# A change to a kernel

A Trainium2 kernel in raw Bass. Each change is traced through the code before it is run; then its result is given, and at the end why.

## The inputs

From the reference program:

~~~python
kernel_name = 'mk_xattn_ffn_d1_seqx_r4_7722c1'
~~~

The reference program's inputs, by name, type and shape:

~~~text
x: float32 [32, 128, 256]
ctx_512: float32 [32, 128, 128]
L0_xattn_Wq: float32 [256, 256]
L0_xattn_bq: float32 [256]
L0_xattn_Wk: float32 [128, 256]
L0_xattn_bk: float32 [256]
L0_xattn_Wv: float32 [128, 256]
L0_xattn_bv: float32 [256]
L0_xattn_Wo: float32 [256, 256]
L0_xattn_bo: float32 [256]
L0_ffn_router_w: float32 [256, 8]
L0_ffn_router_b: float32 [8]
L0_ffn_routed_w1: float32 [8, 256, 128]
L0_ffn_routed_w3: float32 [8, 256, 128]
L0_ffn_routed_w2: float32 [8, 128, 256]
L0_ffn_shared_w1: float32 [2, 256, 128]
L0_ffn_shared_w3: float32 [2, 256, 128]
L0_ffn_shared_w2: float32 [2, 128, 256]
~~~

## The kernel

This version passes the check below. Parts that the changes do not touch are left out, as marked.

~~~python
from contextlib import ExitStack
import concourse.bass as bass
from concourse import mybir
F32 = mybir.dt.float32
F32R = mybir.dt.float32r
BF16 = mybir.dt.bfloat16
ALU = mybir.AluOpType
ACT = mybir.ActivationFunctionType
AX = mybir.AxisListType
NB, T, D = 32, 128, 256
DC = 128
H, DK = 16, 16
E_SH, E_RT, HID = 2, 8, 128
NE = E_SH + E_RT
B = 4
G = NB // B
TG = B * T
C = D // 128
HC = 128 // DK
NQ = H // 4
EPS = 1e-5
PARTS = 3
Q_PART = [0, 1, 2, 0, 1, 0]
K_PART = [2, 1, 0, 1, 0, 0]
RUNS = [[(0, 3, 0), (3, 2, 0), (5, 1, 0)], [(0, 3, 0), (3, 2, 1), (5, 1, 2)]]
KD = len(Q_PART) * DK
KM = KD + PARTS
VW = 32
WQ = 0
WK = WQ + C * D
WV = WK + D
WO = WV + D
ATT_W = WO + C * D
RW = ATT_W
W1 = ATT_W
W3 = W1 + NE * C * HID
W2 = W3 + NE * C * HID
ALL_W = W2 + NE * D
FFN_W = NE * C * HID
STAGE_COLS = [(0, ATT_W), (W1, W3), (W3, W2), (W2, ALL_W)]
STAGE_COUNT = [5 * 16, 9 * 16, 13 * 16, 15 * 16]
FRONT = 9
XT0, XT1, CT, Q0, Q1, K0, K1, V01, V23 = range(FRONT)
FRONT_PE = {(4, 0): XT0, (4, 3): XT1, (5, 1): CT, (5, 3): Q0, (6, 0): Q1, (6, 1): K0, (6, 3): K1, (9, 0): V01}
SPLIT_T = {(4, 0): 0, (4, 3): 1, (5, 1): 2}
FIRST_PART = {(5, 3): 0, (6, 0): 1, (6, 1): 2, (6, 4): 3}
OTHER_PARTS = {(6, -1): 0, (6, 2): 1, (6, 3): 2, (7, -1): 3}
TAKE_V = {(9, 0): 0}
V23_SLOT = 1
XN_SLOT = 3
TURN = 8
SPARE_Y = 6
S_SLOT, NMT_SLOT, ST_SLOT, WO_SLOT, XN2_SLOT = 0, 1, 2, 3, 4
LIGHT = (0, 1)
RES_SLOT = 4
CHOOSE = {(0, 1): 0, (0, 2): 1, (1, 1): 2, (1, 2): 3, (1, 3): 4, (2, 1): 5, (2, 2): 6}
STATS = {2: (0, 1, 2, 3)}
def build(nc, x, ctx_in, Wq, bq, Wk, bk, Wv, bv, Wo, bo, rw, rb, rw1, rw3, rw2, sw1, sw3, sw2,
          ident_in, before_in, out):
    with ExitStack() as stack:
        def sb(name, shape, dt=F32):
            return stack.enter_context(nc.sbuf_tensor(name, shape, dt))
        def pb(name, shape=(128, 512), dt=F32):
            return stack.enter_context(nc.psum_tensor(name, list(shape), dt))
        def sem(name):
            return stack.enter_context(nc.semaphore(name))
# ... lines 67 to 88 left out
        parts = sb("parts", [128, 2, PARTS, C, TG], BF16)
        q_stack = sb("q_stack", [128, H, TG], BF16)
        k_stack = sb("k_stack", [128, H, TG], BF16)
# ... lines 92 to 97 left out
        hid_hi = [sb(f"hid_hi{i}", [128, TG], F32R) for i in range(2)]
        hid_lo = [sb(f"hid_lo{i}", [128, TG], F32R) for i in range(2)]
        y_gated = sb("y_gated", [128, 2, 2, D])
# ... lines 101 to 127 left out
        before = sb("before", [128, E_RT, E_RT])
# ... lines 129 to 135 left out
        misc = [pb("misc0"), pb("misc1")]
# ... lines 137 to 140 left out
        y_bank = pb("y_bank")
        front_bank = [s_bank, s_bank, s_bank, s_bank, st_bank[0], st_bank[1], s_bank, st_bank[0], st_bank[1]]
        turn_bank = [misc[0], s_bank]
        parts_dram = nc.dram_tensor("parts_dram", [2, C, HC, PARTS, DK, TG], BF16, kind="Internal").ap()
# ... lines 145 to 149 left out
        const_ready = sem("const_ready")
        pool_const = sem("pool_const")
        ident_in_done = sem("ident_in_done")
        x_loaded = sem("x_loaded")
# ... lines 154 to 156 left out
        xn01_ready = sem("xn01_ready")
        xn23_ready = sem("xn23_ready")
        res_ready = sem("res_ready")
        front_full = sem("front_full")
        front_hi = sem("front_hi")
        front_lo = sem("front_lo")
        proj_ready = sem("proj_ready")
        part1_ready = sem("part1_ready")
        rest_ready = sem("rest_ready")
        part2_ready = sem("part2_ready")
        part3_ready = sem("part3_ready")
        v_ready = sem("v_ready")
        parts_out = sem("parts_out")
        stack_in = sem("stack_in")
        s_full = sem("s_full")
        s_max = sem("s_max")
        nm_ready = sem("nm_ready")
        nmT_full = sem("nmT_full")
        nmT_ready = sem("nmT_ready")
        nm_in = [sem(f"nm_in{b}") for b in range(B)]
        st_full = [sem(f"st_full{i}") for i in range(2)]
        exp_done = [sem(f"exp_done{i}") for i in range(2)]
# ... lines 179 to 207 left out
        y_full = sem("y_full")
        y_taken = sem("y_taken")
        y01_taken = sem("y01_taken")
        acc01_done = sem("acc01_done")
# ... lines 212 to 216 left out
        DVE_LN = 9
        DVE_ATT = 6 * B
        DVE_FFN = 6
        Y_USES = 2 * NE
        CONST_DMAS = 6
        def wait_if(eng, g, semaphore, value):
            if not (isinstance(g, int) and g == 0):
                eng.wait_ge(semaphore, value)
        def score_bank(b, q):
            return st_bank[q // 2] if b < 2 and q % 2 else s_bank
        def y_of(s, b):
            bank = y_bank if b < 2 or 0 < s < SPARE_Y else misc[1] if s else misc[0]
            return bank[:, (b % 2) * D:(b % 2 + 1) * D]
        def wait_if_counted(eng, gf, s, semaphore, value):
            if not (isinstance(gf, int) and gf == 0 and s == 1):
                eng.wait_ge(semaphore, value)
        def in_slot(g, s, first):
            return s - first if g is not None and 0 <= s - first < B else None
        def in_groups(eng, body):
            body(0, None, None)
            body(1, 0, None)
            body(2, 1, 0)
            with eng.Fori(2, G - 1) as g:
                body(g + 1, g, g - 1)
            body(None, G - 1, G - 2)
            body(None, None, G - 1)
        def before_slot(gf, s):
            if gf is None or (isinstance(gf, int) and gf == 0 and s == 0):
                return None
            return (s - 1) % NE, gf * NE + s - 1
        def y01_count(gf, s):
            return gf * (2 * len(LIGHT)) + (0 if s else -2)
        block = stack.enter_context(nc.Block())
        @block.sync
        def _(sp):
            def rep(ap_1d, n):
                return ap_1d.rearrange("(a n) -> a n", a=1).broadcast_to([128, n])
            def load_x(first):
                sp.dma_start(x_in[:], x[bass.ds(first, B)].rearrange("b p d -> p b d")).then_inc(x_loaded, 16)
            def load_c(first):
                sp.dma_start(c_in[:], ctx_in[bass.ds(first, B)].rearrange("b p d -> p b d")).then_inc(c_loaded, 16)
            def store(g, first):
                sp.wait_ge(acc01_done, (g + 1) * (NE * 2))
                sp.wait_ge(acc23_done, (g + 1) * (NE * 2))
                sp.dma_start(out[bass.ds(first, B)].rearrange("b p d -> p b d"), finished[:]).then_inc(out_done, 16)
            def load_stage(n):
                sp.wait_ge(stage_hi, n)
                sp.wait_ge(stage_lo, n)
                shared, routed, width = ((sw1, rw1, C * HID), (sw3, rw3, C * HID), (sw2, rw2, D))[n - 1]
                for src, lo, hi in ((shared, 0, E_SH), (routed, E_SH, NE)):
                    dst = stage[:, lo * width:hi * width]
                    if n < 3:
                        for c in range(C):
                            sp.dma_start(dst.rearrange("p (e c h) -> p e c h", c=C, h=HID)[:, :, c, :],
                                         src[:, c * 128:(c + 1) * 128, :].rearrange("e p h -> p e h")).then_inc(stage_in, 16)
                    else:
                        sp.dma_start(dst.rearrange("p (e d) -> p e d", d=D),
                                     src.rearrange("e h d -> h e d")).then_inc(stage_in, 16)
# ... lines 275 to 290 left out
            def body(gl, ga, gf):
                if gl is not None:
                    load_from = gl * B if isinstance(gl, int) else sp.snap(gl * B)
                if gf is not None:
                    store_to = (gf - 1) * B if isinstance(gf, int) else sp.snap((gf - 1) * B)
                if gl is not None and not (isinstance(gl, int) and gl == 0):
                    sp.wait_ge(res_ready, gl * B)
                    load_x(load_from)
                    sp.wait_ge(front_full, (gl - 1) * FRONT + CT + 1)
                    load_c(load_from)
                if gf is not None and not (isinstance(gf, int) and gf == 0):
                    store(gf - 1, store_to)
                if isinstance(ga, int) and ga == 0:
                    load_stage(2)
                for s in range(NE):
                    b = in_slot(ga, s, NMT_SLOT)
                    if b is not None:
                        sp.wait_ge(nmT_ready, ga * B + b + 1)
                        for part in range(PARTS):
                            sp.dma_start(q_stack[KD + part:KD + part + 1, :, b * T:(b + 1) * T],
                                         neg_maxT[part * H:(part + 1) * H, b, :]).then_inc(nm_in[b], 16)
                if isinstance(ga, int) and ga == 0:
                    load_stage(3)
                if gl is not None:
                    for n in range(4):
                        side, m = divmod(n, 2)
                        for part, ready in enumerate((part1_ready, part2_ready, part3_ready)):
                            sp.wait_ge(ready, gl * 4 + n + 1)
                            sp.dma_start(parts_dram[side, m, :, (part, PARTS - 1 - part)[side]],
                                         parts[:, side, part, m, :]).then_inc(parts_out, 16)
                        sp.wait_ge(parts_out, (gl * 4 + n + 1) * (PARTS * 16))
                        for block, count, first in RUNS[side]:
                            dst = (q_stack, k_stack)[side][block * DK:(block + count) * DK, m * HC:(m + 1) * HC, :]
                            sp.dma_start(dst, parts_dram[side, m, :, first:first + count].rearrange(
                                "h s d t -> (s d) h t")).then_inc(stack_in, 16)
            in_groups(sp, body)
            store(G - 1, (G - 1) * B)
            sp.wait_ge(out_done, G * 16)
        @block.gpsimd
        def _(pool):
            pool.memset(minus_half[:], -0.5).then_inc(pool_const, 1)
            pool.wait_ge(pool_const, 1)
            pool.memset(v_aug[:, :, :, DK:VW], 1.0).then_inc(pool_const, 1)
            pool.wait_ge(pool_const, 2)
            pool.memset(neg_max[:], 0.0).then_inc(pool_const, 1)
            pool.wait_ge(pool_const, 3)
            pool.memset(k_stack[KD:128, :, :], 1.0).then_inc(pool_const, 1)
            pool.wait_ge(pool_const, 4)
            def accumulate(gf, s):
                e, count = before_slot(gf, s)
                for b in range(B) if s in LIGHT else (2, 3):
                    done, n = (acc01_done, b) if b < 2 else (acc23_done, b - 2)
                    if b < 2:
                        pool.wait_ge(y01_taken, y01_count(gf, s) + n + 1)
                    else:
                        pool.wait_ge(y_taken, count * 2 + n + 1)
                    wait_if_counted(pool, gf, s, done, count * 2 + n)
                    y = y_gated[:, e % 2, n, :] if b >= 2 else prob[s][:, n * D:(n + 1) * D]
                    pool.tensor_tensor((finished if e == NE - 1 else acc)[:, b, :], y,
                                       (x2 if e == 0 else acc)[:, b, :], ALU.add).then_inc(done, 1)
            def body(gl, ga, gf):
                for s in range(NE):
                    if gl is not None and s == XN_SLOT:
                        wait_if(pool, gl, part3_ready, gl * 4)
                        if gf is not None:
                            wait_if(pool, gf, out_done, gf * 16)
                        pool.wait_ge(dve_ln, (gl + 1) * DVE_LN)
                        pool.wait_ge(var_ready, gl + 1)
                        pool.tensor_tensor(rstd[:], var_eps[:], minus_half[:], ALU.pow).then_inc(rstd_ready, 1)
                        pool.wait_ge(pool_const, 4)
                        pool.wait_ge(rstd_ready, gl + 1)
                        for b in (2, 3):
                            pool.tensor_scalar(xn[:, b, :], x_in[:, b, :], mean[:, b:b + 1], rstd[:, b:b + 1],
                                               ALU.subtract, ALU.mult).then_inc(xn23_ready, 1)
                    b = in_slot(ga, s, XN2_SLOT)
                    if b is not None:
                        pool.wait_ge(var2_ready, ga * B + b + 1)
                        pool.tensor_tensor(rstd2[:, b:b + 1], var_eps2[:, b:b + 1], minus_half[:, 0:1],
                                           ALU.pow).then_inc(rstd2_ready, 1)
                    for q in range(-1, NQ + 1):
                        if q == 1 and gf is not None:
                            pool.wait_ge(hid_hi_done, gf * NE + s + 1)
                            pool.tensor_tensor(hid_lo[s % 2][:], hidden[s % 2], hid_hi[s % 2][:].bitcast(F32),
                                               ALU.subtract).then_inc(hid_lo_done, 1)
                        if gl is not None and (s, q) in OTHER_PARTS:
                            n = OTHER_PARTS[s, q]
                            side, m = divmod(n, 2)
                            pool.wait_ge(part2_ready, gl * 4 + n + 1)
                            wait_if(pool, gl, parts_out, gl * (4 * PARTS * 16))
                            pool.tensor_tensor(parts[:, side, 2, m, :], proj[:, n % 2, :], parts[:, side, 1, m, :],
                                               ALU.subtract).then_inc(part3_ready, 1)
                    if gf is not None and s == 0:
                        pool.wait_ge(pairs_ready, gf * 2 + 1)
                        pool.tensor_tensor(pair_eq[:], pair_eq[:], before[:].unsqueeze(1).broadcast_to(
                            [128, B, E_RT, E_RT]), ALU.mult).then_inc(pair_before, 1)
                        pool.wait_ge(pair_before, gf * 2 + 1)
                        pool.wait_ge(pairs_ready, gf * 2 + 2)
                        pool.tensor_tensor(pair_gt[:], pair_gt[:], pair_eq[:], ALU.add).then_inc(pair_before, 1)
                    if before_slot(gf, s):
                        if s == 0 and ga is not None:
                            pool.wait_ge(part3_ready, (ga + 1) * 4)
                        accumulate(gf, s)
                    b = s - RES_SLOT
                    if gl is not None and 0 <= b < B:
                        if isinstance(gl, int) and gl == 0 and b == 0:
                            pool.wait_ge(consts_in, CONST_DMAS * 16)
                        if ga is not None:
                            pool.wait_ge(x2_ready, ga * B + b + 1)
                        pool.tensor_tensor(x_res[:, b, :], x_in[:, b, :], bo_rep[:], ALU.add).then_inc(res_ready, 1)
            in_groups(pool, body)
            pool.wait_ge(out_done, (G - 1) * 16)
            accumulate(G, 0)
        @block.scalar
        def _(act):
            def split_stage(n):
                act.wait_ge(stage_in, STAGE_COUNT[n])
                lo, hi = STAGE_COLS[n]
                act.activation(w_hi[:, lo:hi], stage[:, 0:hi - lo], ACT.Copy).then_inc(stage_hi, 1)
            act.wait_ge(stage_in, STAGE_COUNT[0])
            act.activation(router[:, :, 0:E_RT], stage[:, RW:RW + C * E_RT].rearrange("p (c e) -> p c e", c=C),
                           ACT.Copy).then_inc(router_hi, 1)
            split_stage(0)
            def body(gl, ga, gf):
                def exponentials(b, q):
                    k, use = q % 2, b * (NQ // 2) + q // 2
                    act.wait_ge(st_full[k], ga * (B * NQ // 2) + use + 1)
                    if use:
                        act.wait_ge(pv_done[k], ga * (B * NQ // 2) + use)
                    elif gf is not None and LIGHT[k]:
                        act.wait_ge(acc01_done, (gf * NE + LIGHT[k]) * 2)
                    elif gf is not None:
                        wait_if(act, gf, acc01_done, gf * (NE * 2))
                    act.activation(prob[k][:], st_bank[k][:], ACT.Exp).then_inc(exp_done[k], 1)
                for s in range(NE):
                    bn, bt, bw = (in_slot(ga, s, first) for first in (NMT_SLOT, ST_SLOT, WO_SLOT))
                    if gf is not None:
                        act.wait_ge(h1_full, gf * NE + s + 1)
                        if s:
                            act.wait_ge(v_done, gf * NE + s)
                        act.activation(gate_act, h1_bank[:], ACT.Tanh, scale=0.5).then_inc(tanh_done, 1)
                        if s == 0:
                            act.wait_ge(shifted_ready, gf + 1)
                            act.activation(expo[:], shifted[:], ACT.Exp).then_inc(expo_ready, 1)
                    if gl is not None:
                        front_piece(gl, s, -1)
                    if bn is not None:
                        act.wait_ge(nmT_full, ga * B + bn + 1)
                        act.activation(neg_maxT[0:PARTS * H, bn, :], misc[1][0:PARTS * H, 0:T // 2].bitcast(BF16),
                                       ACT.Copy).then_inc(nmT_ready, 1)
                    if bt is not None:
                        exponentials(bt, 0)
                    if s == NE - 1 and ga is not None:
                        for c in range(C):
                            act.wait_ge(xn2T_full, ga * C + c + 1)
                            if gf is not None and c == 0:
                                act.wait_ge(h3_full, (gf + 1) * NE)
                            act.activation(xn2T_hi[:, c, :], turn_bank[c][:], ACT.Copy).then_inc(xn2T_hi_done, 1)
                    if gf is not None:
                        act.wait_ge(v_done, gf * NE + s + 1)
                        act.activation(hid_hi[s % 2][:], hidden[s % 2], ACT.Copy).then_inc(hid_hi_done, 1)
                    if bw is not None:
                        act.wait_ge(catT_full, ga * B + bw + 1)
                        act.activation(catT_hi[:], misc[1][:, 0:C * T].rearrange("p (c t) -> p c t", c=C),
                                       ACT.Copy).then_inc(catT_hi_done, 1)
                    for q in range(NQ):
                        if q and bt is not None:
                            exponentials(bt, q)
                        if gl is not None:
                            front_piece(gl, s, q)
                    if bt is not None:
                        act.wait_ge(pv_done[1], (ga * B + bt + 1) * (NQ // 2))
                        act.activation(outT[:], misc[0][:], ACT.Copy).then_inc(outT_ready, 1)
                    if before_slot(gf, s):
                        take_y(gf, s)
                    if gl is not None:
                        front_piece(gl, s, 4)
                    if isinstance(gl, int) and gl == 0 and s == 8:
                        split_stage(1)
                    if isinstance(ga, int) and ga == 0 and s in (3, 8):
                        split_stage(2 if s == 3 else 3)
            def take_y(gf, s):
                e, count = before_slot(gf, s)
                gate = [1.0 if e < E_SH else gates[:, b, e - E_SH:e - E_SH + 1] for b in range(B)]
                if s in LIGHT:
                    act.wait_ge(y_full, count * 2 + 1)
                    for b in (0, 1):
                        act.activation(prob[s][:, b * D:(b + 1) * D], y_of(e, b), ACT.Copy, scale=gate[b]).then_inc(y01_taken, 1)
                act.wait_ge(y_full, count * 2 + 2)
                if e == E_SH:
                    act.wait_ge(gates_ready, gf + 1)
                if not (isinstance(gf, int) and gf == 0 and s <= 2):
                    act.wait_ge(acc23_done, count * 2 - 2)
                for b in (2, 3):
                    act.activation(y_gated[:, e % 2, b - 2, :], y_of(e, b), ACT.Copy, scale=gate[b]).then_inc(y_taken, 1)
            def front_piece(gl, s, q):
                if (s, q) in SPLIT_T:
                    n = SPLIT_T[s, q]
                    dst = (xnT_hi[:, 0, :], xnT_hi[:, 1, :], cT_hi[:])[n]
                    act.wait_ge(front_full, gl * FRONT + XT0 + n + 1)
                    act.activation(dst, front_bank[XT0 + n][:], ACT.Copy).then_inc(front_hi, 1)
                if (s, q) in OTHER_PARTS:
                    n = OTHER_PARTS[s, q]
                    side, m = divmod(n, 2)
                    act.wait_ge(rest_ready, gl * 4 + n + 1)
                    act.activation(parts[:, side, 1, m, :], proj[:, n % 2, :], ACT.Copy).then_inc(part2_ready, 1)
                if (s, q) in FIRST_PART:
                    n = FIRST_PART[s, q]
                    side, m = divmod(n, 2)
                    if isinstance(gl, int) and gl == 0 and n == 0:
                        act.wait_ge(const_ready, 3)
                    act.wait_ge(front_full, gl * FRONT + Q0 + n + 1)
                    if n >= 2:
                        act.wait_ge(part3_ready, gl * 4 + n - 1)
                    else:
                        wait_if(act, gl, part3_ready, gl * 4)
                    bias = (bq_quarter, bk_col)[side][:, m:m + 1]
                    act.activation(proj[:, n % 2, :], front_bank[Q0 + n][:], ACT.Identity, bias=bias,
                                   scale=(DK ** -0.5, 1.0)[side]).then_inc(proj_ready, 1)
                    wait_if(act, gl, parts_out, gl * (4 * PARTS * 16))
                    act.activation(parts[:, side, 0, m, :], front_bank[Q0 + n][:], ACT.Identity, bias=bias,
                                   scale=(DK ** -0.5, 1.0)[side]).then_inc(part1_ready, 1)
            in_groups(act, body)
            take_y(G, 0)
        @block.vector
        def _(dve):
            dve.wait_ge(ident_in_done, 16)
            dve.tensor_copy(ident_b[:], ident[:]).then_inc(const_ready, 1)
            def split_stage(n):
                dve.wait_ge(stage_hi, n + 1)
                lo, hi = STAGE_COLS[n]
                dve.tensor_tensor(w_lo[:, lo:hi], stage[:, 0:hi - lo], w_hi[:, lo:hi].bitcast(F32),
                                  ALU.subtract).then_inc(stage_lo, 1)
            def accumulate(gf, s):
                e, count = before_slot(gf, s)
                dve.wait_ge(y_full, count * 2 + 1)
                for b in (0, 1):
                    dve.wait_ge(acc01_done, count * 2 + b)
                    dst = src = acc[:, b, :]
                    if e < E_SH:
                        ins = dve.tensor_tensor(dst, y_of(e, b), src, ALU.add)
                    else:
                        if e == E_SH and b == 0:
                            dve.wait_ge(gates_ready, gf + 1)
                        ins = dve.scalar_tensor_tensor(out=dst, in0=y_of(e, b), scalar=gates[:, b, e - E_SH:e - E_SH + 1],
                                                       in1=src, op0=ALU.mult, op1=ALU.add)
                    ins.then_inc(acc01_done, 1)
            def body(gl, ga, gf):
                steps = {"ln": 0, "att": 0, "ffn": 0}
                def ln_step(ins, wait=True):
                    steps["ln"] += 1
                    ins.then_inc(dve_ln, 1)
                    if wait:
                        dve.wait_ge(dve_ln, gl * DVE_LN + steps["ln"])
                def att_step(ins):
                    steps["att"] += 1
                    ins.then_inc(dve_att, 1)
                    dve.wait_ge(dve_att, ga * DVE_ATT + steps["att"])
                def ffn_step(ins, wait=True):
                    steps["ffn"] += 1
                    ins.then_inc(dve_ffn, 1)
                    if wait:
                        dve.wait_ge(dve_ffn, gf * DVE_FFN + steps["ffn"])
                def row_maximum(b, q):
                    dve.wait_ge(s_full, (ga * B + b) * NQ + q + 1)
                    dve.tensor_reduce(row_max[:, b, 4 * q:4 * q + 4], score_bank(b, q)[:].rearrange("p (h t) -> p h t", h=4),
                                      AX.X, ALU.max).then_inc(s_max, 1)
                def front_piece(s, q):
                    if (s, q) in SPLIT_T:
                        n = SPLIT_T[s, q]
                        hi = (xnT_hi[:, 0, :], xnT_hi[:, 1, :], cT_hi[:])[n]
                        lo = (xnT_lo[:, 0, :], xnT_lo[:, 1, :], cT_lo[:])[n]
                        dve.wait_ge(front_hi, gl * 3 + n + 1)
                        dve.tensor_tensor(lo, front_bank[XT0 + n][:], hi.bitcast(F32), ALU.subtract).then_inc(front_lo, 1)
                    if (s, q) in FIRST_PART:
                        n = FIRST_PART[s, q]
                        side, m = divmod(n, 2)
                        dve.wait_ge(proj_ready, gl * 4 + n + 1)
                        dve.wait_ge(part1_ready, gl * 4 + n + 1)
                        dve.tensor_tensor(proj[:, n % 2, :], proj[:, n % 2, :], parts[:, side, 0, m, :],
                                          ALU.subtract).then_inc(rest_ready, 1)
                    if (s, q) in TAKE_V:
                        take_v(gl, TAKE_V[s, q])
                def take_v(g, n):
                    if isinstance(g, int) and g == 0 and n == 0:
                        dve.wait_ge(pool_const, 2)
                    dve.wait_ge(front_full, g * FRONT + V01 + n + 1)
                    dve.tensor_tensor(v_aug[:, 2 * n:2 * n + 2, :, 0:DK],
                                      front_bank[V01 + n][:].rearrange("p (b h d) -> p b h d", h=H, d=DK),
                                      bv_rep[:].rearrange("p (h d) -> p h d", d=DK).unsqueeze(1).broadcast_to([128, 2, H, DK]),
                                      ALU.add).then_inc(v_ready, 1)
# ... lines 581 to 590 left out
                def turn_low():
                    for c in range(C):
                        dve.wait_ge(xn2T_hi_done, ga * C + c + 1)
                        dve.tensor_tensor(xn2T_lo[:, c, :], turn_bank[c][:], xn2T_hi[:, c, :].bitcast(F32),
                                          ALU.subtract).then_inc(xn2T_lo_done, 1)
                def choose(n):
# ... lines 597 to 602 left out
                    elif n == 2:
                        dve.wait_ge(pair_before, (gf + 1) * 2)
                        ffn_step(dve.tensor_reduce(rank[:], pair_gt[:], AX.X, ALU.add), wait=False)
                    elif n == 3:
                        dve.wait_ge(dve_ffn, gf * DVE_FFN + steps["ffn"])
                        dve.wait_ge(expo_ready, gf + 1)
                        ffn_step(dve.scalar_tensor_tensor(out=chosen[:], in0=rank[:], scalar=1.5, in1=expo[:],
                                                          op0=ALU.is_lt, op1=ALU.mult), wait=False)
                    elif n == 4:
                        dve.wait_ge(dve_ffn, gf * DVE_FFN + steps["ffn"])
                        ffn_step(dve.tensor_reduce(gsum[:], chosen[:], AX.X, ALU.add), wait=False)
                    elif n == 5:
                        dve.wait_ge(dve_ffn, gf * DVE_FFN + steps["ffn"])
                        ffn_step(dve.reciprocal(grec[:], gsum[:]), wait=False)
                    else:
                        dve.wait_ge(dve_ffn, gf * DVE_FFN + steps["ffn"])
                        wait_if(dve, gf, y_taken, gf * (NE * 2))
                        dve.tensor_tensor(gates[:], chosen[:], grec[:].unsqueeze(2).broadcast_to(
                            [128, B, E_RT]), ALU.mult).then_inc(gates_ready, 1)
                def low_cat(b):
                    dve.wait_ge(catT_hi_done, ga * B + b + 1)
                    dve.tensor_tensor(catT_lo[:], misc[1][:, 0:C * T].rearrange("p (c t) -> p c t", c=C),
                                      catT_hi[:].bitcast(F32), ALU.subtract).then_inc(catT_lo_done, 1)
                for s in range(NE):
# ... lines 627 to 640 left out
                    if bw is not None:
# ... lines 642 to 644 left out
                        dve.tensor_tensor(cat[:].rearrange("p (h d) -> p h d", h=H), tok[:, :, 0:DK],
                                          rden[:].unsqueeze(2).broadcast_to([128, H, DK]), ALU.mult).then_inc(cat_ready, 1)
                    if ga is not None and s == V23_SLOT:
                        take_v(ga, 1)
# ... lines 649 to 666 left out
                    for q in range(NQ):
# ... lines 668 to 675 left out
                        if q == 2 and bw is not None:
                            dve.wait_ge(wo_full, ga * B + bw + 1)
                            dve.wait_ge(res_ready, (ga + 1) * B)
                            if gf is not None and bw == 0:
                                dve.wait_ge(acc01_done, (gf * NE + 1) * 2)
                                dve.wait_ge(acc23_done, (gf * NE + 1) * 2)
                            dve.tensor_tensor(x2[:, bw, :], misc[1][:, 0:D], x_res[:, bw, :], ALU.add).then_inc(x2_ready, 1)
                            dve.wait_ge(x2_ready, ga * B + bw + 1)
                            dve.bn_stats(stats2[:, bw, :], x2[:, bw, :]).then_inc(dve_att, 1)
# ... lines 685 to 697 left out
                    if gl is not None and s == XN_SLOT:
                        wait_if(dve, gl, part3_ready, gl * 4)
                        if gf is not None:
                            wait_if(dve, gf, out_done, gf * 16)
# ... lines 702 to 706 left out
                    if bs is not None:
                        nm = [neg_max[:, bs, p * H:(p + 1) * H] for p in range(PARTS)]
                        if isinstance(ga, int) and ga == 0 and bs == 0:
                            dve.wait_ge(pool_const, 3)
                        dve.wait_ge(s_max, (ga * B + bs + 1) * NQ)
                        wait_if(dve, ga, nmT_full, ga * B)
# ... lines 713 to 717 left out
                    if gl is not None and s in STATS:
                        if s == min(STATS):
                            dve.wait_ge(x_loaded, (gl + 1) * 16)
                            wait_if(dve, gl, xn23_ready, gl * 2)
                        for b in STATS[s]:
                            ln_step(dve.bn_stats(stats[:, b, :], x_in[:, b, :]), wait=False)
                    if gl is not None and s == max(STATS):
                        even, odd = stats[:, :, 0:3], stats[:, :, 3:6]
                        dve.wait_ge(dve_ln, gl * DVE_LN + steps["ln"])
                        ln_step(dve.tensor_tensor(mean_parts[:, 0, :], even[:, :, 1], odd[:, :, 1], ALU.add), wait=False)
                        ln_step(dve.tensor_tensor(mean_parts[:, 1, :], even[:, :, 1], odd[:, :, 1], ALU.subtract), wait=False)
                        ln_step(dve.scalar_tensor_tensor(out=mean_parts[:, 2, :], in0=even[:, :, 2], scalar=D * EPS,
                                                         in1=odd[:, :, 2], op0=ALU.add, op1=ALU.add))
# ... lines 731 to 735 left out
                    if isinstance(gl, int) and gl == 0 and s == B:
# ... lines 737 to 740 left out
                        dve.wait_ge(consts_in, CONST_DMAS * 16)
                        dve.tensor_scalar(bq_quarter[:], bq_col[:], DK ** -0.5, None, ALU.mult).then_inc(const_ready, 1)
                    if isinstance(gl, int) and gl == 0 and s == 8:
                        split_stage(1)
# ... lines 745 to 751 left out
        def _(pe):
            def three(out_ap, terms):
                n = len(terms)
                for i, (lh, ll, rh, rl) in enumerate(terms):
                    pe.matmul(out_ap, lh, rh, start=(i == 0), stop=False)
                    pe.matmul(out_ap, ll, rh, start=False, stop=False)
                    ins = pe.matmul(out_ap, lh, rl, start=False, stop=(i == n - 1))
                return ins
            def weights(start, size):
                return w_hi[:, start:start + size], w_lo[:, start:start + size]
            pe.wait_ge(ident_in_done, 16)
            def front(gl, ga, use):
                bank = front_bank[use]
                if use in (XT0, XT1):
                    m = use - XT0
                    if m == 0:
                        if ga is not None:
                            pe.wait_ge(s_max, (ga + 1) * (B * NQ))
                        pe.wait_ge(xn01_ready, (gl + 1) * 2)
                        pe.wait_ge(xn23_ready, (gl + 1) * 2)
                    else:
                        pe.wait_ge(front_lo, gl * 3 + 1)
# ... lines 774 to 790 left out
                elif use in (K0, K1):
# ... lines 792 to 794 left out
                    if m == 1:
                        pe.wait_ge(part1_ready, gl * 4 + 1)
                    ins = three(bank[:], [(*weights(WK + m * 128, 128), cT_hi[:], cT_lo[:])])
                else:
                    n = use - V01
                    if n == 0:
                        pe.wait_ge(part1_ready, gl * 4 + 2)
                    else:
                        pe.wait_ge(s_max, gl * (B * NQ) + NQ)
                    for b in (2 * n, 2 * n + 1):
                        tok = slice(b * T, (b + 1) * T)
                        ins = three(bank[:, (b % 2) * D:(b % 2 + 1) * D],
                                    [(cT_hi[:, tok], cT_lo[:, tok], *weights(WV, D))])
                ins.then_inc(front_full, 1)
            def down(gf, s, half):
                e, count = before_slot(gf, s)
                k = e % 2
                if half == 0:
                    pe.wait_ge(hid_lo_done, count + 1)
                if half == 0:
                    if e == 0:
                        if not (isinstance(gf, int) and gf == 0):
                            pe.wait_ge(y01_taken, y01_count(gf, s))
                    elif e == 1:
                        pe.wait_ge(y01_taken, y01_count(gf, 1) + 2)
                    elif e <= SPARE_Y:
                        pe.wait_ge(y_taken, count * 2)
                    else:
                        pe.wait_ge(acc01_done, count * 2)
                elif e == 0:
                    pe.wait_ge(logits_out, gf + 1)
                elif e < SPARE_Y:
                    pe.wait_ge(acc01_done, count * 2 + 2)
                elif e > SPARE_Y:
                    pe.wait_ge(y_taken, count * 2)
                for b in (2 * half, 2 * half + 1):
                    tok = slice(b * T, (b + 1) * T)
                    ins = three(y_of(e, b), [(hid_hi[k][:, tok], hid_lo[k][:, tok], *weights(W2 + e * D, D))])
                ins.then_inc(y_full, 1)
            def body(gl, ga, gf):
                def up(which, s):
                    bank, start = ((h1_bank, W1), (h3_bank, W3))[which]
                    if s == 0 and which == 0:
                        pe.wait_ge(stage_lo, 4)
                    if s:
                        pe.wait_ge((u_done, v_done)[which], gf * NE + s)
                    else:
                        wait_if(pe, gf, (u_done, v_done)[which], gf * NE)
                    three(bank[:], [(*weights(start + (s * C + c) * HID, HID), xn2T_hi[:, c, :], xn2T_lo[:, c, :])
                                    for c in range(C)]).then_inc((h1_full, h3_full)[which], 1)
                def scores(b, q):
                    taken = (ga * B + b) * NQ + q
                    if b == 0 and q == 0:
                        pe.wait_ge(stack_in, (ga + 1) * (12 * 16))
                    elif b == 0 and q == 1:
                        pe.wait_ge(v_ready, ga * 2 + 1)
                    elif b == 0 and q == 3:
# ... lines 852 to 865 left out
                def scores_t(b, q):
                    k, use = q % 2, b * (NQ // 2) + q // 2
                    if q == 0:
                        if isinstance(ga, int) and ga == 0 and b == 0:
                            pe.wait_ge(pool_const, 4)
                        pe.wait_ge(nm_in[b], (ga + 1) * (PARTS * 16))
                    if use:
                        pe.wait_ge(exp_done[k], ga * (B * NQ // 2) + use)
                    else:
                        pe.wait_ge(s_max, (ga * B + 1) * NQ + 2 + 2 * k)
                    tok = slice(b * T, (b + 1) * T)
                    for j in range(4):
                        ins = pe.matmul(st_bank[k][:, j * T:(j + 1) * T], k_stack[0:KM, 4 * q + j, tok],
                                        q_stack[0:KM, 4 * q + j, tok], start=True, stop=True)
                    ins.then_inc(st_full[k], 1)
                def values(b, q):
                    k, use = q % 2, b * (NQ // 2) + q // 2
                    pe.wait_ge(exp_done[k], ga * (B * NQ // 2) + use + 1)
                    if b == 0 and q == 0:
                        pe.wait_ge(v_ready, (ga + 1) * 2)
                    if q == 0 and b == 0:
                        if gf is not None:
                            pe.wait_ge(y_taken, (gf * NE + 1) * 2)
                    elif q == 0:
                        pe.wait_ge(cat_ready, ga * B + b)
                    for j in range(4):
                        ins = pe.matmul(misc[0][j * VW:(j + 1) * VW, q * T:(q + 1) * T], v_aug[:, b, 4 * q + j, :],
                                        prob[k][:, j * T:(j + 1) * T], start=True, stop=True)
                    ins.then_inc(pv_done[k], 1)
                def turn_maximum(bn, bw):
                    pe.wait_ge(nm_ready, ga * B + bn + 1)
                    if bn == 0:
                        if gf is not None:
                            wait_if(pe, gf, y_taken, gf * (NE * 2))
                    elif bw:
                        pe.wait_ge(x2_ready, ga * B + bw)
# ... lines 902 to 907 left out
                for s in range(NE):
# ... lines 909 to 911 left out
                    if bw is not None:
                        pe.wait_ge(outT_ready, ga * B + bw + 1)
                        for q in range(NQ):
                            ins = pe.transpose(misc[0][:, q * T:(q + 1) * T], outT[:, q * T:(q + 1) * T], ident[:])
                        ins.then_inc(out_tok_full, 1)
                    if bs is not None:
# ... lines 918 to 922 left out
                    if gf is not None:
                        up(1, s)
                    if bn:
                        turn_maximum(bn, bw)
                    if bs is not None:
                        scores(bs, 1)
                    if bt:
                        scores_t(bt, 0)
                    if before_slot(gf, s):
                        down(gf, s, 0)
                    if bt == 0:
                        scores_t(bt, 0)
                    if bw is not None:
                        pe.wait_ge(cat_ready, ga * B + bw + 1)
                        if bn is not None:
                            pe.wait_ge(nmT_ready, ga * B + bn + 1)
                        elif bw:
                            pe.wait_ge(x2_ready, ga * B + bw)
                        for c in range(C):
                            ins = pe.transpose(misc[1][:, c * T:(c + 1) * T], cat[:, c * 128:(c + 1) * 128], ident[:])
                        ins.then_inc(catT_full, 1)
                    for q in range(NQ):
# ... lines 945 to 950 left out
                        if q == 2 and bs is None and bw is not None:
                            pe.wait_ge(catT_lo_done, ga * B + bw + 1)
                            three(misc[1][:, 0:D], [(catT_hi[:, c, :], catT_lo[:, c, :], *weights(WO + c * D, D))
                                                    for c in range(C)]).then_inc(wo_full, 1)
                        if q == 2 and bs is not None and bt == 0:
# ... lines 956 to 960 left out
                        if q == 2 and bs is not None and bt != 0:
                            scores(bs, 3)
                        if q == 2 and bs is not None and bw is not None:
                            pe.wait_ge(catT_lo_done, ga * B + bw + 1)
                            three(misc[1][:, 0:D], [(catT_hi[:, c, :], catT_lo[:, c, :], *weights(WO + c * D, D))
                                                    for c in range(C)]).then_inc(wo_full, 1)
                    if before_slot(gf, s):
                        if (s - 1) % NE == SPARE_Y and ga is not None:
                            pe.wait_ge(x2_ready, (ga + 1) * B)
                        down(gf, s, 1)
                    if bt is not None:
                        values(bt, NQ - 1)
                    if ga is not None and s == TURN:
                        pe.wait_ge(xn2_ready, (ga + 1) * B)
                        if gl is not None:
                            pe.wait_ge(part1_ready, gl * 4 + 4)
                        else:
                            pe.wait_ge(s_max, (ga + 1) * (B * NQ))
                        for c in range(C):
# ... lines 980 to 983 left out
                if ga is not None:
                    pe.wait_ge(xn2T_lo_done, (ga + 1) * C)
                    for b in range(B):
                        tok = slice(b * T, (b + 1) * T)
                        both = misc[0][:, b * 2 * E_RT:(b + 1) * 2 * E_RT]
                        for c in range(C):
# ... lines 990 to 998 left out
_INS = ["x", "ctx_512", "L0_xattn_Wq", "L0_xattn_bq", "L0_xattn_Wk", "L0_xattn_bk", "L0_xattn_Wv", "L0_xattn_bv",
        "L0_xattn_Wo", "L0_xattn_bo", "L0_ffn_router_w", "L0_ffn_router_b", "L0_ffn_routed_w1", "L0_ffn_routed_w3",
        "L0_ffn_routed_w2", "L0_ffn_shared_w1", "L0_ffn_shared_w3", "L0_ffn_shared_w2"]
def kernel(**inputs):
# ... lines 1003 to 1012 left out
    for name, a in given:
        arrays[f"in_{name}"] = a
        args.append(nc.dram_tensor(f"in_{name}", a.shape, mb.dt.from_np(a.dtype), kind="ExternalInput").ap())
    args.append(nc.dram_tensor("out_x", (NB, T, D), F32, kind="ExternalOutput").ap())
# ... lines 1017 to 1020 left out
~~~

## The check

Each version is built for the chip and then run in the instruction-level simulator with its race detector on. The run must end, and the outputs must be finite and agree with the reference within bounds. A version can fail by a data race, a semaphore race, a deadlock, NaN or inf, wrong values, a read of memory that it has not written, or a refusal by the build. The simulator fills memory that was never written with NaN and refuses most reads of bytes that still belong to an earlier tile.

## Change 1, to the kernel above

~~~diff
--- before.py
+++ after.py
@@ -166,7 +166,7 @@
         part2_ready = sem("part2_ready")
         part3_ready = sem("part3_ready")
         v_ready = sem("v_ready")
-        parts_out = sem("parts_out")
+        parts_out = [sem(f"parts_out{m}") for m in range(C)]
         stack_in = sem("stack_in")
         s_full = sem("s_full")
         s_max = sem("s_max")
@@ -224,8 +224,8 @@
                 eng.wait_ge(semaphore, value)
         def score_bank(b, q):
             return st_bank[q // 2] if b < 2 and q % 2 else s_bank
-        def y_of(s, b):
-            bank = y_bank if b < 2 or 0 < s < SPARE_Y else misc[1] if s else misc[0]
+        def y_of(s, b, alone=False):
+            bank = y_bank if b < 2 or (0 < s < SPARE_Y and not alone) else misc[1] if s else misc[0]
             return bank[:, (b % 2) * D:(b % 2 + 1) * D]
         def wait_if_counted(eng, gf, s, semaphore, value):
             if not (isinstance(gf, int) and gf == 0 and s == 1):
@@ -312,17 +312,20 @@
                 if isinstance(ga, int) and ga == 0:
                     load_stage(3)
                 if gl is not None:
-                    for n in range(4):
-                        side, m = divmod(n, 2)
-                        for part, ready in enumerate((part1_ready, part2_ready, part3_ready)):
-                            sp.wait_ge(ready, gl * 4 + n + 1)
-                            sp.dma_start(parts_dram[side, m, :, (part, PARTS - 1 - part)[side]],
-                                         parts[:, side, part, m, :]).then_inc(parts_out, 16)
-                        sp.wait_ge(parts_out, (gl * 4 + n + 1) * (PARTS * 16))
-                        for block, count, first in RUNS[side]:
-                            dst = (q_stack, k_stack)[side][block * DK:(block + count) * DK, m * HC:(m + 1) * HC, :]
-                            sp.dma_start(dst, parts_dram[side, m, :, first:first + count].rearrange(
-                                "h s d t -> (s d) h t")).then_inc(stack_in, 16)
+                    for n in range(5):
+                        if n < 4:
+                            side, m = divmod(n, 2)
+                            for part, ready in enumerate((part1_ready, part2_ready, part3_ready)):
+                                sp.wait_ge(ready, gl * 4 + n + 1)
+                                sp.dma_start(parts_dram[side, m, :, (part, PARTS - 1 - part)[side]],
+                                             parts[:, side, part, m, :]).then_inc(parts_out[n % 2], 16)
+                        if n:
+                            side, m = divmod(n - 1, 2)
+                            sp.wait_ge(parts_out[(n - 1) % 2], (gl * 2 + (n + 1) // 2) * (PARTS * 16))
+                            for block, count, first in RUNS[side]:
+                                dst = (q_stack, k_stack)[side][block * DK:(block + count) * DK, m * HC:(m + 1) * HC, :]
+                                sp.dma_start(dst, parts_dram[side, m, :, first:first + count].rearrange(
+                                    "h s d t -> (s d) h t")).then_inc(stack_in, 16)
             in_groups(sp, body)
             store(G - 1, (G - 1) * B)
             sp.wait_ge(out_done, G * 16)
@@ -334,8 +337,6 @@
             pool.wait_ge(pool_const, 2)
             pool.memset(neg_max[:], 0.0).then_inc(pool_const, 1)
             pool.wait_ge(pool_const, 3)
-            pool.memset(k_stack[KD:128, :, :], 1.0).then_inc(pool_const, 1)
-            pool.wait_ge(pool_const, 4)
             def accumulate(gf, s):
                 e, count = before_slot(gf, s)
                 for b in range(B) if s in LIGHT else (2, 3):
@@ -357,7 +358,7 @@
                         pool.wait_ge(dve_ln, (gl + 1) * DVE_LN)
                         pool.wait_ge(var_ready, gl + 1)
                         pool.tensor_tensor(rstd[:], var_eps[:], minus_half[:], ALU.pow).then_inc(rstd_ready, 1)
-                        pool.wait_ge(pool_const, 4)
+                        pool.wait_ge(pool_const, 3)
                         pool.wait_ge(rstd_ready, gl + 1)
                         for b in (2, 3):
                             pool.tensor_scalar(xn[:, b, :], x_in[:, b, :], mean[:, b:b + 1], rstd[:, b:b + 1],
@@ -376,7 +377,7 @@
                             n = OTHER_PARTS[s, q]
                             side, m = divmod(n, 2)
                             pool.wait_ge(part2_ready, gl * 4 + n + 1)
-                            wait_if(pool, gl, parts_out, gl * (4 * PARTS * 16))
+                            wait_if(pool, gl, parts_out[m], gl * (2 * PARTS * 16))
                             pool.tensor_tensor(parts[:, side, 2, m, :], proj[:, n % 2, :], parts[:, side, 1, m, :],
                                                ALU.subtract).then_inc(part3_ready, 1)
                     if gf is not None and s == 0:
@@ -386,6 +387,10 @@
                         pool.wait_ge(pair_before, gf * 2 + 1)
                         pool.wait_ge(pairs_ready, gf * 2 + 2)
                         pool.tensor_tensor(pair_gt[:], pair_gt[:], pair_eq[:], ALU.add).then_inc(pair_before, 1)
+                    if isinstance(gl, int) and gl == 0 and s == XN_SLOT:
+                        pool.wait_ge(xn23_ready, 2)
+                        pool.memset(k_stack[KD:128, :, :], 1.0).then_inc(pool_const, 1)
+                        pool.wait_ge(pool_const, 4)
                     if before_slot(gf, s):
                         if s == 0 and ga is not None:
                             pool.wait_ge(part3_ready, (ga + 1) * 4)
@@ -461,14 +466,14 @@
                         act.wait_ge(pv_done[1], (ga * B + bt + 1) * (NQ // 2))
                         act.activation(outT[:], misc[0][:], ACT.Copy).then_inc(outT_ready, 1)
                     if before_slot(gf, s):
-                        take_y(gf, s)
+                        take_y(gf, s, ga is None)
                     if gl is not None:
                         front_piece(gl, s, 4)
                     if isinstance(gl, int) and gl == 0 and s == 8:
                         split_stage(1)
                     if isinstance(ga, int) and ga == 0 and s in (3, 8):
                         split_stage(2 if s == 3 else 3)
-            def take_y(gf, s):
+            def take_y(gf, s, alone=False):
                 e, count = before_slot(gf, s)
                 gate = [1.0 if e < E_SH else gates[:, b, e - E_SH:e - E_SH + 1] for b in range(B)]
                 if s in LIGHT:
@@ -481,7 +486,7 @@
                 if not (isinstance(gf, int) and gf == 0 and s <= 2):
                     act.wait_ge(acc23_done, count * 2 - 2)
                 for b in (2, 3):
-                    act.activation(y_gated[:, e % 2, b - 2, :], y_of(e, b), ACT.Copy, scale=gate[b]).then_inc(y_taken, 1)
+                    act.activation(y_gated[:, e % 2, b - 2, :], y_of(e, b, alone), ACT.Copy, scale=gate[b]).then_inc(y_taken, 1)
             def front_piece(gl, s, q):
                 if (s, q) in SPLIT_T:
                     n = SPLIT_T[s, q]
@@ -506,7 +511,7 @@
                     bias = (bq_quarter, bk_col)[side][:, m:m + 1]
                     act.activation(proj[:, n % 2, :], front_bank[Q0 + n][:], ACT.Identity, bias=bias,
                                    scale=(DK ** -0.5, 1.0)[side]).then_inc(proj_ready, 1)
-                    wait_if(act, gl, parts_out, gl * (4 * PARTS * 16))
+                    wait_if(act, gl, parts_out[m], gl * (2 * PARTS * 16))
                     act.activation(parts[:, side, 0, m, :], front_bank[Q0 + n][:], ACT.Identity, bias=bias,
                                    scale=(DK ** -0.5, 1.0)[side]).then_inc(part1_ready, 1)
             in_groups(act, body)
@@ -806,7 +811,7 @@
                         ins = three(bank[:, (b % 2) * D:(b % 2 + 1) * D],
                                     [(cT_hi[:, tok], cT_lo[:, tok], *weights(WV, D))])
                 ins.then_inc(front_full, 1)
-            def down(gf, s, half):
+            def down(gf, s, half, alone=False):
                 e, count = before_slot(gf, s)
                 k = e % 2
                 if half == 0:
@@ -817,19 +822,19 @@
                             pe.wait_ge(y01_taken, y01_count(gf, s))
                     elif e == 1:
                         pe.wait_ge(y01_taken, y01_count(gf, 1) + 2)
-                    elif e <= SPARE_Y:
+                    elif e <= SPARE_Y and not alone:
                         pe.wait_ge(y_taken, count * 2)
                     else:
                         pe.wait_ge(acc01_done, count * 2)
                 elif e == 0:
                     pe.wait_ge(logits_out, gf + 1)
-                elif e < SPARE_Y:
+                elif e < SPARE_Y and not alone:
                     pe.wait_ge(acc01_done, count * 2 + 2)
-                elif e > SPARE_Y:
+                elif e > SPARE_Y or alone:
                     pe.wait_ge(y_taken, count * 2)
                 for b in (2 * half, 2 * half + 1):
                     tok = slice(b * T, (b + 1) * T)
-                    ins = three(y_of(e, b), [(hid_hi[k][:, tok], hid_lo[k][:, tok], *weights(W2 + e * D, D))])
+                    ins = three(y_of(e, b, alone), [(hid_hi[k][:, tok], hid_lo[k][:, tok], *weights(W2 + e * D, D))])
                 ins.then_inc(y_full, 1)
             def body(gl, ga, gf):
                 def up(which, s):
@@ -929,7 +934,7 @@
                     if bt:
                         scores_t(bt, 0)
                     if before_slot(gf, s):
-                        down(gf, s, 0)
+                        down(gf, s, 0, ga is None)
                     if bt == 0:
                         scores_t(bt, 0)
                     if bw is not None:
@@ -967,7 +972,7 @@
                     if before_slot(gf, s):
                         if (s - 1) % NE == SPARE_Y and ga is not None:
                             pe.wait_ge(x2_ready, (ga + 1) * B)
-                        down(gf, s, 1)
+                        down(gf, s, 1, ga is None)
                     if bt is not None:
                         values(bt, NQ - 1)
                     if ga is not None and s == TURN:
~~~

### Trace

1. Hunks in order.
 - `parts_out` becomes a list of C = 2 semaphores.
 - `y_of` gains `alone`, which moves b = 2, 3 of experts 1 to 5 from `y_bank` to `misc[1]`.
 - The SP parts loop becomes `range(5)`, with stack loads one trip behind.
 - The Pool memset of `k_stack[KD:128]` leaves the preamble.
 - The Pool wait before the xn work drops from `pool_const` 4 to 3.
 - Pool's `parts_out` wait is now per m.
 - The memset returns in body gl = 0 at s = 3.
 - `take_y` and its reads take `alone`.
 - Act's `parts_out` wait is per m.
 - `down` gets `alone`, new waits and a new destination; both PE calls pass `ga is None`.

2. SP loop for gl = 0. Trip n issues three DMAs with `then_inc(parts_out[n % 2], 16)`, so 48 each.
 - n = 0: [0] gets 48, no load.
 - n = 1: [1] gets 48; wait [0] >= (0 + 1)*48 = 48.
 - n = 2: [0] heads for 96; wait [1] >= (3//2)*48 = 48.
 - n = 3: [1] heads for 96; wait [0] >= 96.
 - n = 4: no parts; wait [1] >= 96.
 Each group adds 96 to each semaphore, so gl = 3 starts at 288 and n = 4 waits 384; gl = 7 ends at 768. The counts agree.

3. Can increments of two trips mix under one wait? The Trainium skill's DMA page warns that two DMAs in flight on one semaphore can fill each other's count. While [0] is awaited for trip 0, only trip 1's DMAs are newer, and they use [1]. Trip 2's DMAs on [0] are issued after the trip-1 wait, and trip 3's on [1] after the trip-2 wait. The next group's trip 0 follows the wait for 96 on [0]. The three DMAs of one trip share a semaphore, but the wait asks for their full sum. Splitting in two is what keeps this exact.

4. Overwriting `parts`. Act writes `parts[:, side, 0, m, :]` after `wait_if(act, gl, parts_out[m], gl * (2 * PARTS * 16))`, and Pool writes part 2 after the same threshold. For gl = 3 that is 288, all DMAs of groups 0 to 2 for that m, both sides. Increments of group 3 on that semaphore are issued only after SP itself saw 288, so they cannot stand in. Part 1 is written after `rest_ready`, which follows `part1_ready` of the same n, hence the same wait.

5. Are `parts_dram`, `q_stack` and `k_stack` still ordered? Trip n writes `parts_dram[side, m]` for n while the load in that trip reads n - 1, a different [side, m]. Across groups, SP waits `nmT_ready` for all four b of ga = gl - 1 before its parts loop; those come after `scores`, which waited `stack_in` >= (ga + 1)*192, so the old reads are finished. The stack writes come later than before. Their condition still includes `part1_ready`, issued by Act at (5, 3), after `exponentials(3, 3)` at s = 4 waited for the last `st_full`, so PE has read the old stacks. Twelve loads per group (3 runs, 4 trips) keep 12*16.

6. Could delaying the load of n until parts of n + 1 are ready close a cycle? `part3_ready` for n + 1 needs the front matmul, Act, DVE and Pool in group gl, plus previous-group `parts_out`. The printed `stack_in` wait is that of `scores` for the next body. No cycle.

7. Moved memset. Pool preamble counts `pool_const` 1, 2, 3. At gl = 0, s = 3 it computes rstd, waits `pool_const` 3, computes two xn, then waits `xn23_ready` >= 2, both its own increments, then memset gives 4. `minus_half` needs 1, `take_v` waits 2, `neg_max` use waits 3; none covers `k_stack`. The rows 96 to 127 are disjoint from the DMA rows: RUNS[1] covers blocks 0 to 5, rows 0 to 95. Partition start 96 and the instruction are as before.

8. Who reads rows 96 and up first? `scores_t` takes `k_stack[0:KM]`, KM = 99, and for ga = 0, b = 0 waits `pool_const` 4. That is body 1, and Pool reaches 4 in body 0. Part of `scores` is left out; its operand rows are not printed and are not guessed at. q_stack's rows 96 to 98 come from the maxima that `scores` produces. `row_maximum` cannot depend on them sensibly, and `scores` begins in body 1 after `stack_in`, itself behind Pool's `part3_ready`, which Pool issues only after its own memset wait at s = 3. So even a wider read would find the rows written and ordered.

9. Last body: gl = ga = None, gf = G - 1 = 7. Act and PE both pass `ga is None` for slots 0 to 9. DVE reads `y_of(e, b)` only for b = 0, 1, always `y_bank`. Final `take_y(G, 0)` has e = 9, which picks `misc[1]` with or without `alone`. In the earlier body (None, 7, 6), `alone` is False on both sides. Addresses agree.

10. Waits of `down` there.
 - s = 0: e = 9, `acc01_done` and `y_taken` as before.
 - s = 1: e = 0, count 70, branches unchanged, b = 2, 3 in `misc[0]`.
 - s = 2: e = 1, count 71. Half 0 waits Act's taking of e = 0. Half 1 waits `y_taken` >= 142, meaning every take through count 70, including e = 9's read of `misc[1]`.
 - s = 3: e = 2, count 72. Half 0 waits `acc01_done` >= 144, both DVE reads of e = 1 in `y_bank`. Half 1 waits `y_taken` >= 144, Act's read of e = 1 in `misc[1]`.
 - s = 7: e = 6, count 76, thresholds 152 on both; formerly half 1 had no wait, now it does.
 - s = 8, 9 keep the old forms.

11. Does dropping `y_taken` from half 0 of e = 2 to 6 leave `y_bank` exposed? Its only readers then are DVE, for b = 0, 1, and `acc01_done` covers both. Can Pool's light increments stand in? DVE waits `count * 2 + b` before each of its own, so the order is total. The PSUM bank conflict rule is kept: PE writes `misc[1]` only after Act finished, `y_bank` only after DVE.

12. Other `misc[1]` users in the last body: nmT, catT and wo need ga. The last x2 read of group 7 was in the previous body, before `x2_ready` (ga + 1)*B, on which PE waited for e = 6. Accumulation groups stay consecutive: b = 2 completes before b = 3 starts in the bank.

13. Hidden buffers: half 1 no longer waits `acc01_done`. Act rewrites `hid_hi[s % 2]` after `take_y` of slot s - 1 saw `y_full` count*2 + 2, which is PE's last read of that pair; Pool's `hid_lo` follows `hid_hi_done`. `y_gated` keeps `acc23_done`. Cycle check: half 1 of e needs Act's take of e - 1, which needs its half 1 and Pool's e - 3; all earlier.

14. Weighing: no fault was found. The riskiest new access is PE writing `misc[1]` for e = 1 to 5 in the last body, closed by `pe.wait_ge(y_taken, count * 2)`; the second is the pipelined `parts_out`, closed by its parity split. The unseen remainder could matter through another use of `parts_out` or `pool_const`. The forecast is a pass.

Verdict before the run: it passes the check (chance of passing: 92 in 100).

### Result

The version passed the check.

## Why change 1 passed

A near version failed with a data race:

~~~text
RaceCondition: Serialization hazard (Pool instruction with Q7 core 6 writing SBUF partitions 96-111 then Pool instruction with Q7 core 0 writing SBUF partitions 96-111): the earlier instruction is Pool instruction #11 and engine Pool is only synchronized with Pool instructions through #9 when the current instruction issues; two Q7 cores both reading, or both writing, the same 16 SBUF partitions at the same time can corrupt data and hang the Pool engine (seen on trn2 hardware). Make the Pool engine wait for the earlier instruction's completion before it issues the current one.
Earlier instruction:
[cut]
~~~

From that version to this one (the hunks that bear on the fault; 9 others are left out):

~~~diff
--- before.py
+++ after.py
@@ -389,4 +389,5 @@
                         pool.tensor_tensor(pair_gt[:], pair_gt[:], pair_eq[:], ALU.add).then_inc(pair_before, 1)
                     if isinstance(gl, int) and gl == 0 and s == XN_SLOT:
+                        pool.wait_ge(xn23_ready, 2)
                         pool.memset(k_stack[KD:128, :, :], 1.0).then_inc(pool_const, 1)
                         pool.wait_ge(pool_const, 4)
~~~

The place easiest to break is the moved `pool.memset(k_stack[KD:128, :, :], 1.0)`. `KD` is 96, and the Q7 cores are counted from the operand's start partition, so core 0 writes partitions 96-111. Just before it on Pool stand the two `pool.tensor_scalar(xn[:, b, :], ...)` calls over all 128 partitions, where core 6 writes 96-111. The buffers differ; the partition group is the same.

The near version lacked `pool.wait_ge(xn23_ready, 2)`. Its message names exactly this pair of cores on 96-111. The earlier instruction, #11, is likely the b = 3 `xn` write. #9 is likely the `pow`, already awaited through `rstd_ready`. The added wait needs both `xn23_ready` increments of gl = 0, so both writes are complete before the memset issues. `pool.wait_ge(pool_const, 4)` then holds the next Pool instruction back. Before the change, `pool.wait_ge(pool_const, 3)` in the preamble protected the memset.

The deciding rule, in the message, is that two cores must not both write the same 16 partitions at once. The Trainium skill's GPSIMD page supports its basis: consecutive Pool instructions are no barrier between cores.

The other edits hold. `parts_out` alternates by parity with exact sums, and in the last body `y_taken` guards `misc[1]` while `acc01_done` guards `y_bank` from expert 2 on (`y01_taken` still does for experts 0 and 1).

The trace in hindsight. The forecast was right. Steps 2 to 4 and 9 to 13 carry the `parts_out` and last-body changes; their recounted thresholds (384, 768, 142, 144, 152) stand. One detail is false: step 5 puts `exponentials(3, 3)` at s = 4, but `ST_SLOT` is 2, so b = 3 falls at s = 5. It still runs just before the front piece at (5, 3), so the ordering that step 5 draws from it holds.

The gap is in step 7: it records `xn23_ready` >= 2 and "rows 96 to 127", yet never asks which Q7 core serves them, so the line that decides the near version is passed over. Step 14 ranks the `misc[1]` write and `parts_out` as riskiest and omits the memset.

Step 8 rests partly on left-out lines of `scores` and on a guess, "cannot depend on them sensibly". The pass settles that doubt, and the one about unseen uses of `parts_out` or `pool_const`, for the simulator only. Chip: not run.

To carry over. When a Pool instruction with a nonzero start partition is moved next to full-range Pool instructions, map each one's Q7 cores from its own start partition and check for a completion wait on both sides, even when the buffers differ.
